# Path-aligned attention, quantised feed-forward, cross-attention and two-of-eight expert routing

A Trainium2 kernel in raw Bass, and a series of changes to it. Each change is traced through the code, then its result is given.

The kernel runs blocks in sequence over 16 tiles of 128 tokens kept in `m.x`: an alignment scan with a backtrack, a quantised feed-forward layer, twelve-head cross-attention, routing, and expert layers whose results are gathered back. In the tile blocks each compute engine has its own stream, built by `pipeline`, which gives every stage a lag in tiles and issues the stages of one turn in the listed order. Most per-tile buffers come in pairs indexed by the tile's parity `p`, and matmul results sit in fixed PSUM banks. Most handovers are semaphores counted in tiles: a wait at `t + 1` asks for tile `t` itself, and a wait at `t - 1` asks that tile `t - 2`, the previous user of the same buffer, is finished. The alignment scan and backtrack are chains of vector instructions, ordered by counters such as `s_scan`, `s_bnd` and `s_hop`.

## The inputs

The reference program's inputs, by name, type and shape:

~~~text
x: float32 [8, 256, 256]
ctx_1024: float32 [8, 77, 256]
g_xattn: float32 [2]
g_ffn: float32 [2]
L0_ffn_ln1_g: float32 [256]
L0_ffn_ln1_b: float32 [256]
L0_ffn_w1: float32 [1024, 256]
L0_ffn_b1: float32 [1024]
L0_ffn_ln2_g: float32 [1024]
L0_ffn_ln2_b: float32 [1024]
L0_ffn_w2: float32 [256, 1024]
L0_ffn_b2: float32 [256]
L1_xattn_tab_g: float32 [256]
L1_xattn_tab_b: float32 [256]
L1_xattn_vid_g: float32 [256]
L1_xattn_vid_b: float32 [256]
L1_xattn_Wq: float32 [256, 768]
L1_xattn_Wk: float32 [256, 768]
L1_xattn_Wv: float32 [256, 768]
L1_xattn_q_g: float32 [768]
L1_xattn_q_b: float32 [768]
L1_xattn_k_g: float32 [768]
L1_xattn_k_b: float32 [768]
L1_xattn_Wo: float32 [768, 256]
L1_xattn_bo: float32 [256]
L1_ffn_W1: float32 [8, 256, 1024]
L1_ffn_b1: float32 [8, 1024]
L1_ffn_W2: float32 [8, 1024, 256]
L1_ffn_b2: float32 [8, 256]
L1_ffn_Wg: float32 [256, 8]
L1_ffn_bg: float32 [8]
~~~

## The kernel

This version passes the check below. Parts that the changes do not touch are left out, as marked.

~~~python
from contextlib import ExitStack
import concourse.bass as bass
from concourse import mybir
F32, F16, BF16 = mybir.dt.float32, mybir.dt.float16, mybir.dt.bfloat16
I32, U32 = mybir.dt.int32, mybir.dt.uint32
ALU = mybir.AluOpType
ACT = mybir.ActivationFunctionType
AX = mybir.AxisListType
P = 128
B, TQ, D = 8, 256, 256
S = 77
TILES = B * TQ // P
KD = D // P
HID = 1024
HT = HID // P
HEADS, DH = 12, 64
INNER = HEADS * DH
PAIRS = INNER // P
NE = 8
LN_EPS = 1e-5
BIG = 1e30
MAGIC = 12582912.0
CH, LAG = 4, 2
CW = TQ // CH
PADR = LAG * (CH - 1)
RING = 12
STEPS = -(-(S + PADR) // RING) * RING
DROWS = PADR + STEPS + (STEPS - S) % 2
GROUP = 4
SLOTS = (2 * B * TQ - NE) // P + NE
# ... lines 31 to 35 left out
    def take(self, parts, cols, dtype=F32, at=None):
        if at is not None:
            self.at = at
        words = cols if dtype in (F32, I32, U32) else cols // 2
        view = self.tensor[0:parts, self.at:self.at + words]
        self.at += words
        assert self.at <= self.tensor.shape[1], self.at
        return view if dtype == F32 else view.bitcast(dtype)
def bcast(vector, parts):
    return vector.rearrange("(o n) -> o n", o=1).broadcast_to([parts, vector.shape[0]])
def allocate(nc, ctx, m):
    def region(name, cols):
        return Region(ctx.enter_context(nc.sbuf_tensor(name, [P, cols], F32)))
    psum = ctx.enter_context(nc.psum_tensor("banks", [P, 8, 512], F32))
# ... lines 50 to 77 left out
def align(nc, ctx, m, a):
    def sem(name):
        return nc.alloc_semaphore(name)
    dist_dram = nc.dram_tensor("dist_dram", [B, DROWS, TQ], F32, kind="Internal").ap()
    cost_dram = nc.dram_tensor("cost_dram", [CH * B, STEPS, CW], F32, kind="Internal").ap()
    jump_dram = nc.dram_tensor("jump_dram", [B, S, TQ], F16, kind="Internal").ap()
# ... lines 84 to 129 left out
    NPAD = PADR // 2 + -(-(DROWS - PADR - S) // 2)
# ... lines 131 to 147 left out
    with nc.Block() as block:
# ... lines 149 to 342 left out
        def _(pe):
# ... lines 344 to 424 left out
            turn_keys(B - 1)
            pe.wait_ge(s_hop, S)
            pe.wait_ge(s_wTc, 4)
            for k in range(2):
# ... lines 429 to 431 left out
        def _(dve):
# ... lines 433 to 438 left out
            for q in range(4):
                dve.wait_ge(s_x[q], 16)
                for t in range(4 * q, 4 * q + 4):
                    dve.bn_stats(stats[:, t, :], m.x[:, t, :]).then_inc(s_st, 1)
                for t in range(4 * q, 4 * q + 4):
                    dve.wait_ge(s_st, t + 1)
                    dve.bn_aggr(mv[:, t, :], stats[:, t, :]).then_inc(s_mv, 1)
            dve.wait_ge(s_const, 4)
            def transposed_context(b):
# ... lines 448 to 450 left out
                dve.tensor_scalar(ctxT[b % 2], m.bank(2 + b % 2)[:, 0, 0:KD * S].rearrange("p (k s) -> p k s", k=KD),
                                  -2.0, None, ALU.mult).then_inc(s_cTc, 1)
            for q in range(4):
                dve.wait_ge(s_r, q + 1)
# ... lines 455 to 475 left out
                dve.tensor_tensor(sq[:, 0, :], sq[:, 0, :], sq[:, 2, :], ALU.mult).then_inc(s_ar, 1)
                dve.wait_ge(s_ar, b + 1)
                dve.tensor_tensor(drow[:, b, :], sq[:, 0, :], sq[:, 1, :], ALU.add).then_inc(s_dr, 1)
            dve.wait_ge(s_init, 6)
            dve.wait_ge(s_dist, 16 * CH)
            to_right = [(p - B) % (CH * B) for p in range(CH * B)]
            def step(base, u, turn_no=0):
                t = base + u
                start = isinstance(base, int) and u == 0
                prev, row = ring[:, (u - 1) % RING, :], ring[:, u, :]
                if not start:
                    dve.wait_ge(s_scan, t)
                    if not (isinstance(base, int) and u < 3):
                        dve.wait_ge(s_bnd, t - 2)
                dve.tensor_tensor(diag, prev[:, 1:CW + 1], prev[:, 0:CW], ALU.min).then_inc(s_min, 1)
                if not start:
                    dve.stream_shuffle(shifted[:, u % 2:u % 2 + 1], prev[:, CW:CW + 1], to_right).then_inc(s_shf, 1)
                dve.wait_ge(s_min, t + 1)
                if not (isinstance(base, int) and u < 2):
                    dve.wait_ge(s_bnd, t - 1)
                if u % GROUP == 0 and not isinstance(base, int):
                    dve.wait_ge(s_cost[u // GROUP], 16 * turn_no)
                dve.tensor_tensor_scan(row[:, 1:CW + 1], diag, dist[:, bass.ds(t, 1), :].rearrange("p t w -> p (t w)"),
                                       first if start else row[:, 0:1], ALU.min, ALU.add).then_inc(s_scan, 1)
                if not start:
                    dve.wait_ge(s_shf, t)
                    dve.tensor_tensor(ring[:, (u + 1) % RING, 0:1], shifted[:, u % 2:u % 2 + 1], floor, ALU.max).then_inc(s_bnd, 1)
            for u in range(RING):
                step(0, u)
            with dve.Fori(1, STEPS // RING) as turn_no:
                for u in range(RING):
                    step(turn_no * RING, u, turn_no)
            for g in range(RING // GROUP):
                dve.wait_ge(s_cost[g], 16 * STEPS // RING)
            for buf in (cost, above):
                dve.memset(buf[:, :, 0:1], BIG).then_inc(s_cm, 1)
            dve.memset(above[0:1, :, 1:W1], BIG).then_inc(s_cm, 1)
            dve.wait_ge(s_cm, 3)
# ... lines 514 to 516 left out
            dve.tensor_tensor(best, up, corner, ALU.min).then_inc(s_F, 1)
            dve.tensor_tensor(turn, corner, up, ALU.is_le).then_inc(s_F, 1)
            dve.wait_ge(s_F, 1)
            dve.tensor_tensor(stay, left, best, ALU.is_ge).then_inc(s_F, 1)
# ... lines 521 to 527 left out
            scan.then_inc(s_F, 1)
            dve.wait_ge(s_F, 6)
            dve.tensor_copy(djump[:, :, 0:1], jump[:, :, 0:1]).then_inc(s_cm, 1)
            dve.tensor_tensor(djump[:, :, 1:TQ], jump[:, :, 1:TQ], jump[:, :, 0:TQ - 1], ALU.subtract)\
               .then_inc(s_F, 1)
            dve.wait_ge(s_djld, 16)
            HOPS = 4
            with dve.Fori(0, (S - 1) // HOPS) as n:
                for u in range(HOPS):
                    here = n * -HOPS + (S - 1 - u)
                    dve.wait_ge(s_hop, n * HOPS + (u + 1))
                    dve.scalar_tensor_tensor(hopjunk, m.iota[0:B, :], path[:, bass.ds(here + 1, 1)],
                                             djump_b[:, bass.ds(here, 1), :].rearrange("p i j -> p (i j)"),
                                             ALU.is_le, ALU.mult,
                                             accum_out=path[:, bass.ds(here, 1)]).then_inc(s_hop, 1)
def pipeline(eng, stages, count, head):
    assert head % 2 == 0
    depth = max(lag for _, lag in stages)
    def turn(k):
        for stage, lag in stages:
            if 0 <= k - lag < count:
                stage(k - lag, (k - lag) % 2)
    for k in range(head):
        turn(k)
    tail = max(head, (count - 2) // 2 * 2)
    if head < tail:
        with eng.Fori(head // 2, tail // 2) as i:
            for u in range(2):
                for stage, lag in stages:
                    stage(i * 2 + (u - lag), (u - lag) % 2)
    for k in range(tail, count + depth):
        turn(k)
# ... lines 560 to 570 left out
def ffn(nc, ctx, m, a):
    def sem(name):
        return nc.alloc_semaphore("f_" + name)
# ... lines 574 to 577 left out
    def pair(cols, dtype=F32, parts=P):
        return [arena.take(parts, cols, dtype) for _ in range(2)]
# ... lines 580 to 588 left out
    HEAD = 8
# ... lines 590 to 592 left out
    def work(t):
        return m.x[:, bass.ds(t, 1), :].rearrange("p t d -> p (t d)")
    with nc.Block() as block:
        @block.sync
        def _(sp):
            for dst, src in ((b1, a["L0_ffn_b1"]), (g2, a["L0_ffn_ln2_g"]), (c2, a["L0_ffn_ln2_b"]), (g1, a["L0_ffn_ln1_g"]),
                             (c1, a["L0_ffn_ln1_b"]), (b2, a["L0_ffn_b2"])):
                sp.dma_start(dst, bcast(src, P)).then_inc(q["ld"], 16)
            sp.dma_start(m.wa.rearrange("p (k n) -> p k n", k=KD),
                         a["L1_xattn_Wq"].rearrange("(k p) n -> p k n", p=P)).then_inc(m.ld_attn, 16)
            sp.dma_start(m.wb.rearrange("p (k n) -> p k n", k=PAIRS),
                         a["L1_xattn_Wo"].rearrange("(k p) n -> p k n", p=P)).then_inc(m.ld_attn, 16)
            for dst, src in ((m.qg, a["L1_xattn_q_g"]), (m.qb, a["L1_xattn_q_b"]), (m.vg, a["L1_xattn_vid_g"]),
                             (m.vb, a["L1_xattn_vid_b"]), (m.bo, a["L1_xattn_bo"])):
                sp.dma_start(dst, bcast(src, P)).then_inc(m.ld_attn, 16)
            sp.dma_start(m.early.tensor[:, :].rearrange("p (e k h) -> p e k h", e=NE, k=KD),
                         a["L1_ffn_W1"].rearrange("e (k p) h -> p e k h", p=P)).then_inc(m.ld_w1, 16)
        @block.gpsimd
        def _(pool):
            wait = Waits(pool, sem("tick_pool"))
            pool.memset(magic, MAGIC).then_inc(q["start"], 1)
            pool.memset(unmagic, -MAGIC).then_inc(q["start"], 1)
            def rstd1(t, p):
                wait(q["mv1"], t + 1, alone=True)
                wait(q["h"], t - 1, alone=True)
                pool.tensor_scalar(r1[p], mv1[p][:, 1:2], 1.0 + LN_EPS, LN_EPS * LN_EPS, ALU.mult,
                                   ALU.add).then_inc(q["v1"], 1)
                wait(q["v1"], t + 1)
                pool.tensor_tensor(r1[p], r1[p], m.power[:, 0:1], ALU.pow).then_inc(q["r1"], 1)
            def mean2(t, p):
                wait(q["g"], t + 1, alone=True)
                wait(q["t2"], t - 1, alone=True)
                pool.tensor_scalar(neg2[p], sum2[p], -1.0 / HID, None, ALU.mult).then_inc(q["neg2"], 1)
            def rstd2(t, p):
                wait(q["sq2"], t + 1, alone=True)
                wait(q["t2"], t - 1, alone=True)
                pool.tensor_scalar(r2[p], sq2[p], 1.0 / HID, LN_EPS, ALU.mult, ALU.add).then_inc(q["v2"], 1)
                wait(q["v2"], t + 1)
                pool.tensor_tensor(r2[p], r2[p], m.power[:, 0:1], ALU.pow).then_inc(q["r2"], 1)
            def affine2(t, p):
                wait(q["t2"], t + 1)
                pool.tensor_tensor(w[p], w[p], g2, ALU.mult).then_inc(q["n2"], 1)
                wait(q["n2"], t + 1)
                pool.tensor_tensor(w[p], w[p], c2, ALU.add).then_inc(q["h2"], 1)
            pipeline(pool, [(mean2, 3), (rstd2, 3), (rstd1, 0), (affine2, 4)], TILES, HEAD)
        @block.scalar
        def _(act):
            wait = Waits(act, sem("tick_act"))
            act.wait_ge(q["start"], 2)
            def scale1(t, p):
                wait(q["sc1"], t + 1)
# ... lines 644 to 653 left out
            def gelu(t, p):
                wait(q["z"], t + 1)
                wait(q["neg2"], t - 1)
                act.activation(z[p], z[p], ACT.Gelu, accum_out=sum2[p]).then_inc(q["g"], 1)
            def square(t, p):
                wait(q["neg2"], t + 1)
                wait(q["v2"], t - 1)
                wait(q["sq2"], t)
                act.activation(junk, z[p], ACT.Square, bias=neg2[p], accum_out=sq2[p]).then_inc(q["sq2"], 1)
            def scale2(t, p):
                wait(q["sc2"], t + 1)
# ... lines 665 to 716 left out
        def _(dve):
            wait = Waits(dve, sem("tick_dve"))
            dve.wait_ge(q["ld"], 96)
            def path_mask(b):
                v0, v1 = (m.vT[:, k, bass.ds(b, 1)] for k in range(2))
                wait(q["mask"], b)
                dve.tensor_scalar(half_mask, m.iota[0:S, :], v0, None, ALU.is_ge).then_inc(q["mhalf"], 1)
                wait(q["mhalf"], b + 1)
                dve.scalar_tensor_tensor(mask, m.iota[0:S, :], v1, half_mask, ALU.is_le, ALU.mult)\
                   .then_inc(q["mask"], 1)
            def next_mask(t, p):
                if p and not (isinstance(t, int) and t == TILES - 1):
                    wait(q["E"], t + 1)
                    path_mask((t + 1) // 2)
            def add_aligned(t, p):
                wait(q["E"], t + 1)
                dve.scalar_tensor_tensor(work(t), m.bank(0)[:, 0, 0:D], m.tanh[:, 0:1], work(t),
# ... lines 734 to 739 left out
            def quant(t, p, k, am, inv, sc, f, src, wscale):
# ... lines 741 to 745 left out
                dve.tensor_tensor(f[p], inv[p], wscale, ALU.mult).then_inc(q["f" + k], 1)
            def norm1(t, p):
                wait(q["r1"], t + 1)
                wait(q["hq"], t - 1)
                wait(q["z"], t - 1)
                dve.scalar_tensor_tensor(h[p], work(t), mv1[p][:, 0:1], g1, ALU.subtract, ALU.mult)\
                   .then_inc(q["t1"], 1)
                wait(q["t1"], t + 1)
                dve.scalar_tensor_tensor(h[p], h[p], r1[p], c1, ALU.mult, ALU.add).then_inc(q["h"], 1)
                wait(q["h"], t + 1)
                quant(t, p, "1", am1, inv1, sc1, f1, h[p], m.wscale[:, 0:1])
            def hidden(t, p):
                wait(q["Z"], t + 1)
                wait(q["f1"], t + 1)
                wait(q["t2"], t - 1)
                dve.scalar_tensor_tensor(z[p], m.bank(2 + 2 * p, 2).rearrange("p n j -> p (n j)"), f1[p], b1,
                                         ALU.mult, ALU.add).then_inc(q["z"], 1)
            def center2(t, p):
                wait(q["neg2"], t + 1)
                wait(q["sq2"], t + 1)
                wait(q["zq"], t - 1)
                wait(q["r2"], t + 1)
                dve.tensor_scalar(w[p], z[p], neg2[p], r2[p], ALU.add, ALU.mult).then_inc(q["t2"], 1)
            def range2(t, p):
                wait(q["h2"], t + 1)
                wait(q["f2"], t - 1)
                quant(t, p, "2", am2, inv2, sc2, f2, w[p], m.wscale[:, 1:2])
            def add_out(t, p):
                wait(q["Y"], t + 1)
                wait(q["f2"], t + 1)
                wait(q["x2"], t)
                dve.scalar_tensor_tensor(out1, m.bank(7)[:, 0, 0:D], f2[p], b2,
                                         ALU.mult, ALU.add).then_inc(q["y"], 1)
                wait(q["y"], t + 1)
                dve.scalar_tensor_tensor(work(t), out1, m.tanh[:, 2:3], work(t), ALU.mult, ALU.add)\
                   .then_inc(q["x2"], 1)
            path_mask(0)
            pipeline(dve, [(hidden, 3), (norm1, 1), (center2, 4), (add_aligned, 0), (next_mask, 0), (range2, 5),
                           (add_out, 6)], TILES, HEAD)
def cap(n):
    return min(n, TILES) if isinstance(n, int) else n
def attention(nc, ctx, m, a):
    def sem(name):
        return ctx.enter_context(nc.semaphore("a_" + name))
    arena = m.arena
    arena.at = 0
    def pair(cols):
        return [arena.take(P, cols) for _ in range(2)]
    h, hT = arena.take(P, D), arena.take(P, D)
    qn, qT, prob, o, oT = pair(INNER), pair(INNER), pair(HEADS * S), pair(INNER), pair(INNER)
    pT = arena.take(S, HEADS * P).rearrange("s (h j) -> s h j", h=HEADS)
    kb = arena.take(P, PAIRS * S).rearrange("p (i s) -> p i s", i=PAIRS)
    out1 = arena.take(P, D)
    st, mv, r = pair(6), pair(2), pair(1)
    spare = m.spare
    m.b2 = spare.take(P, NE * D).rearrange("p (e d) -> p e d", e=NE)
    m.logit = spare.take(P, TILES * NE).rearrange("p (t e) -> p t e", t=TILES)
    m.b1 = spare.take(NE * HT, P)
    wg = spare.take(P, KD * NE).rearrange("p (k e) -> p k e", k=KD)
# ... lines 805 to 807 left out
    m.y_dram = nc.dram_tensor("y_dram", [TILES * P, D], F32, kind="Internal").ap()
    stq, mvq, rq, top, rden = pair(12), pair(2), pair(1), arena.take(P, HEADS), arena.take(P, HEADS)
    wq = m.wa.rearrange("p (k n) -> p k n", k=KD)
    wo = m.wb.rearrange("p (i n) -> p i n", i=PAIRS)
    HALF = INNER // 2
    HEAD = 10
    names = ("st mv v r t1 h xT hT q stq mvq vq rq qg qn qT qTc kb S top sub exp PT PTc PV rden o oT oTc out o1 x3 "
             "qscale ldg sty mvy vy ry y yp yT G lg").split()
    q = {n: sem(n) for n in names}
    st_y = [sem(f"st_y{p}") for p in range(2)]
    s_ps = m.bank(0, 2)[:, :, 0:HEADS // 2 * S]
    q_ps = m.bank(2, 2)[:, :, 0:HALF]
    t_ps = m.bank(4, 2)[:, :, 0:HALF]
    p_ps = m.bank(6, 2)[:, :, 0:HALF]
    PVW = DH + 1
    pv_ps = [m.bank(3)[:, 0, 0:6 * PVW].rearrange("p (h e) -> p h e", h=6),
             m.bank(2)[:, 0, 0:6 * PVW].rearrange("p (h e) -> p h e", h=6)]
    def work(t):
        return m.x[:, bass.ds(t, 1), :].rearrange("p t d -> p (t d)")
    def halves(x):
        return x.rearrange("p (n c) -> p n c", n=2)
    def tile(x, t):
        return x[:, bass.ds(t, 1), :].rearrange("p t d -> p (t d)")
    with nc.Block() as block:
        @block.sync
        def _(sp):
            wait = Waits(sp, sem("tick_sp"))
            for dst, src in ((wg, a["L1_ffn_Wg"].rearrange("(k p) e -> p k e", p=P)), (bg, bcast(a["L1_ffn_bg"], P)),
                             (m.b1, a["L1_ffn_b1"].rearrange("e (k p) -> (e k) p", p=P)),
                             (m.b2.rearrange("p e d -> p (e d)"), bcast(a["L1_ffn_b2"].rearrange("e d -> (e d)"), P))):
                sp.dma_start(dst, src).then_inc(q["ldg"], 16)
            def store(t, p):
                wait(q["y"], t + 1)
                sp.dma_start(m.y_dram[bass.ds(t * P, P), :], y[p]).then_inc(st_y[p], 16)
            pipeline(sp, [(store, 0)], TILES, 6)
            for p in range(2):
                sp.wait_ge(st_y[p], 16 * TILES // 2)
        @block.gpsimd
        def _(pool):
            wait = Waits(pool, sem("tick_pool"))
            def keys(b):
                pool.tensor_copy(kb, m.kT[:, :, bass.ds(b, 1), :].rearrange("p i b s -> p i (b s)"))\
                    .then_inc(q["kb"], 1)
            def rstd(t, p):
                wait(q["mv"], t + 1, alone=True)
                wait(q["h"], t - 1, alone=True)
                pool.tensor_scalar(r[p], mv[p][:, 1:2], 1.0 + LN_EPS, LN_EPS * LN_EPS, ALU.mult, ALU.add)\
                    .then_inc(q["v"], 1)
                wait(q["v"], t + 1)
                pool.tensor_tensor(r[p], r[p], m.power[:, 0:1], ALU.pow).then_inc(q["r"], 1)
            def rstd_q(t, p):
                wait(q["mvq"], t + 1, alone=True)
                wait(q["qn"], t - 1, alone=True)
                pool.tensor_scalar(rq[p], mvq[p][:, 1:2], LN_EPS, None, ALU.add).then_inc(q["vq"], 1)
                wait(q["vq"], t + 1)
                pool.tensor_tensor(rq[p], rq[p], m.power[:, 0:1], ALU.pow).then_inc(q["rq"], 1)
            def next_keys(t, p):
                if p and not (isinstance(t, int) and t == TILES - 1):
                    wait(q["S"], t + 1, alone=True)
                    keys((t + 1) // 2)
            def rstd_y(t, p):
                wait(q["mvy"], t + 1, alone=True)
                wait(q["y"], t - 1, alone=True)
                pool.tensor_scalar(ry[p], mvy[p][:, 1:2], LN_EPS, None, ALU.add).then_inc(q["vy"], 1)
                wait(q["vy"], t + 1)
                pool.tensor_tensor(ry[p], ry[p], m.power[:, 0:1], ALU.pow).then_inc(q["ry"], 1)
            keys(0)
            pipeline(pool, [(rstd, 0), (rstd_q, 2), (next_keys, 3), (rstd_y, 5)], TILES, HEAD)
        @block.scalar
        def _(act):
            wait = Waits(act, sem("tick_act"))
            def copy_x(t, p):
                wait(q["xT"], t + 1)
                wait(q["q"], t)
                act.activation(hT, m.bank(6)[:, 0, 0:D], ACT.Copy).then_inc(q["hT"], 1)
            def copy_q(t, p):
                wait(q["qT"], t + 1)
                wait(q["S"], t - 1)
                act.activation(halves(qT[p]), t_ps, ACT.Copy).then_inc(q["qTc"], 1)
            def exponent(t, p):
                wait(q["sub"], t + 1)
                act.activation(prob[p], prob[p], ACT.Exp).then_inc(q["exp"], 1)
            def copy_p(n):
                def stage(t, p):
                    wait(q["PT"], t * 2 + n + 1)
                    wait(q["PV"], t * 2 - 1 + n)
                    act.activation(halves(pT[:, 6 * n:6 * n + 6, :].rearrange("s h j -> s (h j)")), p_ps[0:S],
                                   ACT.Copy).then_inc(q["PTc"], 1)
                return stage
            def copy_o(t, p):
                wait(q["oT"], t + 1)
                wait(q["out"], t - 1)
                act.activation(halves(oT[p]), t_ps, ACT.Copy).then_inc(q["oTc"], 1)
            def copy_y(t, p):
                wait(q["yp"], t + 1)
                wait(q["xT"], cap(t + 6))
                wait(q["G"], t - 1)
                act.activation(yT[p], m.bank(6)[:, 0, D:2 * D], ACT.Copy).then_inc(q["yT"], 1)
            pipeline(act, [(copy_x, 2), (copy_y, 7), (copy_q, 3), (copy_p(0), 4), (copy_o, 5), (copy_p(1), 4),
                           (exponent, 3)], TILES, HEAD)
        @block.tensor
        def _(pe):
            wait = Waits(pe, sem("tick_pe"))
            pe.wait_ge(m.ld_attn, 112)
            def turn_x(t, p):
                wait(q["h"], t + 1)
                if isinstance(t, int):
                    wait(q["hT"], t)
                wait(q["PTc"], t * 2 - 4)
                for k in range(KD):
                    mm = pe.transpose(m.bank(6)[:, 0, k * P:(k + 1) * P], h[:, k * P:(k + 1) * P], m.ident)
                mm.then_inc(q["xT"], 1)
            def turn_y(t, p):
                wait(q["y"], t + 1)
                wait(q["yT"], t)
                wait(q["PTc"], cap(t + 3) * 2)
                for k in range(KD):
                    mm = pe.transpose(m.bank(6)[:, 0, D + k * P:D + (k + 1) * P], y[p][:, k * P:(k + 1) * P],
                                      m.ident)
                mm.then_inc(q["yp"], 1)
            def logits(t, p):
                if isinstance(t, int) and t == 0:
                    wait(q["ldg"], 64)
                wait(q["yT"], t + 1)
                wait(q["qg"], cap(t + 6))
                wait(q["o"], cap(t + 3) * 2)
                wait(q["lg"], t)
# ... lines 935 to 938 left out
            def query(t, p):
                wait(q["hT"], t + 1)
                if isinstance(t, int):
                    wait(q["qg"], t)
                wait(q["o"], t * 2 - 4)
                for n in range(2):
# ... lines 945 to 948 left out
            def turn_q(t, p):
                wait(q["qn"], t + 1)
                if isinstance(t, int):
                    wait(q["qTc"], t)
                wait(q["oTc"], t - 2)
                for i in range(PAIRS):
                    mm = pe.transpose(t_ps[:, i // 3, i % 3 * P:(i % 3 + 1) * P], qn[p][:, i * P:(i + 1) * P],
                                      m.ident)
                mm.then_inc(q["qT"], 1)
            def scores(t, p):
                b = (t - p) // 2
                wait(q["qTc"], t + 1)
                wait(q["kb"], b + 1)
                wait(q["sub"], t)
                for i in range(HEADS):
                    rows = slice(i % 2 * DH, (i % 2 + 1) * DH)
                    mm = pe.matmul(s_ps[:, i % 2, i // 2 * S:(i // 2 + 1) * S],
                                   qT[p][rows, i // 2 * P:(i // 2 + 1) * P], kb[rows, i // 2, :],
                                   start=True, stop=True)
                mm.then_inc(q["S"], 1)
            def turn_p(n):
                def stage(t, p):
                    wait(q["exp"], t + 1)
                    if not n:
                        wait(q["hT"], cap(t + 3))
                        wait(q["yT"], t - 2)
                    wait(q["PTc"], t * 2 + n)
                    for i in range(6):
                        j = 6 * n + i
                        mm = pe.transpose(p_ps[0:S, i // 3, i % 3 * P:(i % 3 + 1) * P],
                                          prob[p][:, j * S:(j + 1) * S], m.ident)
                    mm.then_inc(q["PT"], 1)
                return stage
            def turn_o(t, p):
                wait(q["o"], t * 2 + 2)
                wait(q["qTc"], cap(t + 3))
                for i in range(PAIRS):
                    mm = pe.transpose(t_ps[:, i // 3, i % 3 * P:(i % 3 + 1) * P], o[p][:, i * P:(i + 1) * P],
                                      m.ident)
                mm.then_inc(q["oT"], 1)
            def output(t, p):
                wait(q["oTc"], t + 1)
                wait(q["qg"], cap(t + 4))
                for i in range(PAIRS):
                    mm = pe.matmul(m.bank(2)[:, 0, 0:D], oT[p][:, i * P:(i + 1) * P], wo[:, i, :],
                                   start=(i == 0), stop=(i == PAIRS - 1))
                mm.then_inc(q["out"], 1)
            def values(n):
                def stage(t, p):
                    b = (t - p) // 2
                    wait(q["PTc"], t * 2 + n + 1)
                    wait(q["qg"], cap(t + 3))
                    if n:
                        wait(q["o1"], t)
                        wait(q["lg"], t - 2)
                    for i in range(6):
                        mm = pe.matmul(pv_ps[n][:, i, :], pT[:, 6 * n + i, :],
                                       m.v[:, bass.ds(b, 1), 2 * i + n, :].rearrange("s b e -> s (b e)"),
                                       start=True, stop=True)
                    mm.then_inc(q["PV"], 1)
                return stage
            pipeline(pe, [(turn_y, 7), (turn_x, 2), (turn_q, 3), (turn_p(0), 4), (query, 2), (turn_o, 5), (scores, 3),
                          (turn_p(1), 4), (logits, 7), (output, 5), (values(0), 4), (values(1), 4)],
                     TILES, HEAD)
        @block.vector
        def _(dve):
            wait = Waits(dve, sem("tick_dve"))
            dve.wait_ge(m.ld_attn, 112)
            dve.tensor_scalar(m.qg, m.qg, DH ** -0.5, None, ALU.mult).then_inc(q["qscale"], 1)
            dve.tensor_scalar(m.qb, m.qb, DH ** -0.5, None, ALU.mult).then_inc(q["qscale"], 1)
            dve.wait_ge(q["qscale"], 2)
            def stats(t, p):
                wait(q["mv"], t - 1, alone=True)
                dve.bn_stats(st[p], work(t)).then_inc(q["st"], 1)
                wait(q["st"], t + 1, alone=True)
                wait(q["r"], t - 1, alone=True)
                dve.bn_aggr(mv[p], st[p]).then_inc(q["mv"], 1)
            def norm(t, p):
                wait(q["r"], t + 1)
                wait(q["xT"], t)
                dve.scalar_tensor_tensor(h, work(t), mv[p][:, 0:1], m.vg, ALU.subtract, ALU.mult)\
                   .then_inc(q["t1"], 1)
                wait(q["t1"], t + 1)
                dve.scalar_tensor_tensor(h, h, r[p], m.vb, ALU.mult, ALU.add).then_inc(q["h"], 1)
            def query_stats(t, p):
                wait(q["q"], t + 1)
                wait(q["mvq"], t - 1)
                for n in range(2):
                    dve.bn_stats(stq[p][:, 6 * n:6 * n + 6], q_ps[:, n, :]).then_inc(q["stq"], 1)
                wait(q["stq"], t * 2 + 2, alone=True)
                wait(q["rq"], t - 1, alone=True)
                dve.bn_aggr(mvq[p], stq[p]).then_inc(q["mvq"], 1)
                wait(q["mvq"], t + 1)
                wait(q["qT"], t - 1)
                dve.scalar_tensor_tensor(halves(qn[p]), q_ps, mvq[p][:, 0:1], halves(m.qg), ALU.subtract,
                                         ALU.mult).then_inc(q["qg"], 1)
            def query_norm(t, p):
                wait(q["rq"], t + 1)
                wait(q["qg"], t + 1)
                dve.scalar_tensor_tensor(qn[p], qn[p], rq[p], m.qb, ALU.mult, ALU.add).then_inc(q["qn"], 1)
            def shift(t, p):
                s4 = s_ps.rearrange("p n (h s) -> p n h s", s=S)
                wait(q["S"], t + 1)
                wait(q["sub"], t)
                dve.tensor_reduce(top.rearrange("p (n h) -> p n h", n=2), s4, AX.X, ALU.max).then_inc(q["top"], 1)
                wait(q["top"], t + 1)
                wait(q["PT"], t * 2 - 2)
                dve.tensor_tensor(prob[p].rearrange("p (n h s) -> p n h s", n=2, s=S), s4,
                                  top.rearrange("p (n h) -> p n h", n=2).unsqueeze(3)
                                  .to_broadcast([P, 2, 6, S]), ALU.subtract).then_inc(q["sub"], 1)
            def average(t, p):
                for n in range(2):
                    wait(q["PV"], t * 2 + n + 1)
                    wait(q["o"], t * 2 + n - 1)
                    dve.reciprocal(rden[:, 6 * n:6 * n + 6], pv_ps[n][:, :, DH]).then_inc(q["rden"], 1)
                    wait(q["rden"], t * 2 + n + 1)
                    wait(q["oT"], t - 1)
                    dve.tensor_tensor(o[p].rearrange("p (h n e) -> p n h e", n=2, e=DH)[:, n],
                                      pv_ps[n][:, :, 0:DH],
                                      rden[:, 6 * n:6 * n + 6].unsqueeze(2).to_broadcast([P, 6, DH]),
                                      ALU.mult).then_inc(q["o"], 1)
            def add_out(t, p):
                wait(q["out"], t + 1)
                wait(q["x3"], t)
                dve.tensor_tensor(out1, m.bank(2)[:, 0, 0:D], m.bo, ALU.add).then_inc(q["o1"], 1)
                wait(q["o1"], t + 1)
                dve.scalar_tensor_tensor(work(t), out1, m.tanh[:, 1:2], work(t), ALU.mult, ALU.add)\
                   .then_inc(q["x3"], 1)
            def stats_y(t, p):
                wait(q["x3"], t + 1, alone=True)
                wait(q["mvy"], t - 1, alone=True)
                dve.bn_stats(sty[p], work(t)).then_inc(q["sty"], 1)
                wait(q["sty"], t + 1, alone=True)
                wait(q["ry"], t - 1, alone=True)
                dve.bn_aggr(mvy[p], sty[p]).then_inc(q["mvy"], 1)
            def norm_y(t, p):
                wait(q["ry"], t + 1)
                wait(q["yp"], t - 1)
                wait(st_y[p], t * 8 - p * 8)
                dve.tensor_scalar(y[p], work(t), mvy[p][:, 0:1], ry[p], ALU.subtract, ALU.mult)\
                   .then_inc(q["y"], 1)
            def keep_logits(t, p):
                if isinstance(t, int) and t == 0:
                    wait(q["ldg"], 64)
                wait(q["G"], t + 1)
                wait(q["out"], cap(t + 3))
                dve.tensor_tensor(tile(m.logit, t), m.bank(2)[:, 0, D:D + NE], bg, ALU.add).then_inc(q["lg"], 1)
            pipeline(dve, [(stats, 0), (query_stats, 2), (norm, 1), (query_norm, 2), (norm_y, 6), (shift, 3),
                           (add_out, 5), (keep_logits, 7), (average, 4), (stats_y, 5)], TILES, HEAD)
def route(nc, ctx, m, a):
    def sem(name):
        return ctx.enter_context(nc.semaphore("r_" + name))
    TE, COPIES = TILES * NE, 2 * TILES
    arena = m.arena
    m.weight = arena.take(P, COPIES, at=0).rearrange("p (c t) -> p c t", c=2)
# ... lines 1104 to 1128 left out
    with nc.Block() as block:
        @block.sync
        def _(sp):
            for e in range(NE):
                sp.dma_start(m.late.tensor[:, e * HT * D:(e + 1) * HT * D].rearrange("p (k d) -> p k d", k=HT),
                             a["L1_ffn_W2"][e].rearrange("(k p) d -> p k d", p=P)).then_inc(m.ld_w2[e], 16)
        @block.gpsimd
        def _(pool):
            pool.memset(ones, 1.0).then_inc(q["const"], 1)
            pool.memset(one, 1.0).then_inc(q["const"], 1)
            pool.wait_ge(q["const"], 2)
            pool.affine_select(out=upper, in_=ones, compare_op=ALU.is_ge, fill=0.0, base=-1,
                               pattern=[[1, P]], channel_multiplier=-1).then_inc(q["const"], 1)
            pool.iota(tokens, [[P, TILES]], base=0, channel_multiplier=1,
                      allow_small_or_imprecise_dtypes=True).then_inc(q["const"], 1)
        @block.scalar
        def _(act):
            act.wait_ge(q["b1T"], 1)
            act.activation(m.b1T.rearrange("p e k -> p (e k)"), m.bank(4)[:, 0, 0:NE * HT], ACT.Copy)\
               .then_inc(q["b1T"], 1)
            act.wait_ge(q["soft"], 2)
            act.activation(prob, prob, ACT.Exp).then_inc(q["e"], 1)
            act.wait_ge(q["soft"], 17)
            act.activation(gap, gap, ACT.Exp).then_inc(q["e"], 1)
        @block.tensor
        def _(pe):
            pe.transpose(m.bank(4)[:, 0, 0:NE * HT], m.b1, m.ident[0:NE * HT, 0:NE * HT]).then_inc(q["b1T"], 1)
            pe.wait_ge(q["const"], 4)
            pe.wait_ge(q["route"], 2)
            pe.matmul(m.bank(5)[:, 0, 0:TE], upper, both.rearrange("p t e -> p (t e)"), start=True, stop=False)
            for t in range(TILES - 1):
                n = TILES - 1 - t
                mm = pe.matmul(m.bank(5)[:, 0, (t + 1) * NE:TE].rearrange("p (t e) -> p t e", e=NE), ones,
                               both[:, t:t + 1, :].to_broadcast([P, n, NE]), start=False, stop=(t == TILES - 2))
            mm.then_inc(q["pe"], 1)
            pe.matmul(m.bank(6)[:, 0, 0:NE], one, used, start=True, stop=True).then_inc(q["pe"], 1)
            pe.wait_ge(q["onehot"], 3)
            for n in range(COPIES):
                mm = pe.matmul(m.bank(7)[:, 0, 0:SLOTS], onlane[:, n, :], inslot[:, n, :],
                               start=(n == 0), stop=(n == COPIES - 1))
            mm.then_inc(q["pe"], 1)
        @block.vector
        def _(dve):
            dve.tensor_reduce(top, logit, AX.X, ALU.max).then_inc(q["soft"], 1)
            dve.wait_ge(q["soft"], 1)
            dve.tensor_tensor(prob, logit, over_e(top), ALU.subtract).then_inc(q["soft"], 1)
            dve.wait_ge(q["e"], 1)
            dve.tensor_reduce(total, prob, AX.X, ALU.add).then_inc(q["soft"], 1)
# ... lines 1177 to 1207 left out
            dve.wait_ge(q["e"], 2)
            dve.tensor_scalar(den, gap, 1.0, None, ALU.add).then_inc(q["soft"], 1)
            dve.wait_ge(q["soft"], 18)
            dve.reciprocal(m.weight[:, 0, :], den).then_inc(q["soft"], 1)
            dve.wait_ge(q["soft"], 19)
            dve.tensor_tensor(m.weight[:, 1, :], gap, m.weight[:, 0, :], ALU.mult).then_inc(q["soft"], 1)
            dve.wait_ge(q["soft"], 20)
            dve.tensor_scalar(m.weight, m.weight, m.tanh[:, 3:4], None, ALU.mult).then_inc(q["soft"], 1)
            dve.wait_ge(q["pe"], 2)
            dve.tensor_scalar(slots, m.bank(6)[:, 0, 0:NE], 1.0 / P, (P - 1.0) / P - 0.5 + 0.5 / P, ALU.mult,
                              ALU.add).then_inc(q["route"], 1)
            dve.wait_ge(q["route"], 3)
            dve.tensor_scalar(slots, slots, MAGIC, None, ALU.add).then_inc(q["route"], 1)
            dve.wait_ge(q["route"], 4)
            dve.tensor_scalar(slots, slots, MAGIC, 1.0, ALU.subtract, ALU.max).then_inc(q["route"], 1)
# ... lines 1223 to 1239 left out
            dve.wait_ge(q["route"], 13)
            dve.tensor_scalar(slot, slot, MAGIC, None, ALU.add).then_inc(q["route"], 1)
            dve.wait_ge(q["route"], 14)
            dve.tensor_scalar(slot, slot, MAGIC, None, ALU.subtract).then_inc(q["route"], 1)
# ... lines 1244 to 1268 left out
def experts(nc, ctx, m, a):
    def sem(name):
        return ctx.enter_context(nc.semaphore("e_" + name))
    arena = m.arena
    arena.at = m.routed_end
    def pair(cols, dtype=F32):
        return [arena.take(P, cols, dtype) for _ in range(2)]
# ... lines 1276 to 1280 left out
    out_dram = nc.dram_tensor("results_dram", [SLOTS * P, D], F32, kind="Internal").ap()
# ... lines 1282 to 1292 left out
        def _(sp):
            wait = Waits(sp, sem("tick_sp"))
            def store(s, p):
                wait(q["res"], s + 1)
                sp.dma_start(out_dram[bass.ds(s * P, P), :], result[p]).then_inc(stored[p], 16)
            pipeline(sp, [(store, 0)], SLOTS, 6)
            sp.wait_ge(stored[0], 16 * ((SLOTS + 1) // 2))
            sp.wait_ge(stored[1], 16 * (SLOTS // 2))
        @block.gpsimd
        def _(pool):
            wait = Waits(pool, sem("tick_pool"))
            def fetch(s, p):
                wait(q["xT"], s - 1, alone=True)
                pool.tensor_copy(col[p], m.token[:, bass.ds(s, 1)]).then_inc(q["col"], 1)
                wait(q["col"], s + 1, alone=True)
                pool.indirect_dma_start(xs[p], None, m.y_dram, bass.IndirectOffsetOnAxis(ap=col[p], axis=0))\
                    .then_inc(ld[p], 16)
            pipeline(pool, [(fetch, 0)], SLOTS, 6)
        @block.scalar
        def _(act):
            wait = Waits(act, sem("tick_act"))
            def copy_x(s, p):
                wait(q["xT"], s + 1)
                wait(q["H"], s)
                act.activation(xT, m.bank(0)[:, 0, 0:D], ACT.Copy).then_inc(q["xTc"], 1)
            def copy_h(s, p):
                wait(q["H"], s + 1)
                wait(q["T"], s)
                act.activation(h.rearrange("p (n j) -> p n j", n=2), h_ps, ACT.Copy).then_inc(q["h"], 1)
            pipeline(act, [(copy_h, 3), (copy_x, 2)], SLOTS, 6)
# ... lines 1323 to 1386 left out
    def work(t):
        return m.x[:, bass.ds(t, 1), :].rearrange("p t d -> p (t d)")
    with nc.Block() as block:
        @block.gpsimd
        def _(pool):
            wait = Waits(pool, sem("tick_pool2"))
            def fetch(t, p):
                wait(q["x2"], t - 1, alone=True)
                pool.tensor_copy(cols[p], m.place[:, bass.ds(t, 1), :].rearrange("p t c -> p (t c)"))\
                    .then_inc(q["cols"], 1)
                wait(q["cols"], t + 1, alone=True)
                for c in range(2):
                    pool.indirect_dma_start(mine[c][p], None, out_dram,
                                            bass.IndirectOffsetOnAxis(ap=cols[p][:, c:c + 1], axis=0))\
                        .then_inc(fetched[c][p], 16)
            pipeline(pool, [(fetch, 0)], TILES, 6)
        @block.vector
        def _(dve):
            wait = Waits(dve, sem("tick_dve2"))
            def add(t, p):
                wait(fetched[0][p], t * 8 - p * 8 + 16)
                dve.scalar_tensor_tensor(work(t), mine[0][p], m.weight[:, 0, bass.ds(t, 1)], work(t), ALU.mult,
                                         ALU.add).then_inc(q["x1"], 1)
                wait(q["x1"], t + 1)
                wait(fetched[1][p], t * 8 - p * 8 + 16)
                dve.scalar_tensor_tensor(work(t), mine[1][p], m.weight[:, 1, bass.ds(t, 1)], work(t), ALU.mult,
                                         ALU.add).then_inc(q["x2"], 1)
            pipeline(dve, [(add, 0)], TILES, 6)
        @block.sync
        def _(sp):
            for n in range(8):
                sp.wait_ge(q["x2"], 2 * n + 2)
                sp.dma_start(out_t[:, 2 * n:2 * n + 2, :], m.x[:, 2 * n:2 * n + 2, :]).then_inc(s_out, 16)
            sp.wait_ge(s_out, 16 * 8)
def build(nc, a):
    with ExitStack() as ctx:
        m = Memory()
        allocate(nc, ctx, m)
        m.ld_attn = ctx.enter_context(nc.semaphore("ld_attn"))
        m.ld_w1 = ctx.enter_context(nc.semaphore("ld_w1"))
        m.ld_w2 = [ctx.enter_context(nc.semaphore(f"ld_w2_{e}")) for e in range(NE)]
# ... lines 1428 to 1435 left out
_INS = ["x", "ctx_1024", "g_xattn", "g_ffn", "L0_ffn_ln1_g", "L0_ffn_ln1_b", "L0_ffn_w1", "L0_ffn_b1",
# ... lines 1437 to 1440 left out
def kernel(**inputs):
# ... lines 1442 to 1446 left out
    for name in _INS:
        array = np.ascontiguousarray(inputs[name])
        arrays[f"in_{name}_dram"] = array
        a[name] = nc.dram_tensor(f"in_{name}_dram", array.shape, mybir.dt.from_np(array.dtype),
                                 kind="ExternalInput").ap()
    a["out"] = nc.dram_tensor("out_dram", [B, TQ, D], F32, kind="ExternalOutput").ap()
# ... lines 1453 to 1456 left out
~~~

## The check

Each version is built for the chip and then run in the instruction-level simulator with its race detector on. The run must end, and the outputs must be finite and agree with the reference within bounds. A version can fail by a data race (a PSUM bank conflict among them), a semaphore race, a deadlock, NaN or inf, wrong values, a read of memory that it has not written, or a refusal by the build. The simulator fills memory that was never written with NaN and refuses most reads of bytes that still belong to an earlier tile.

## Change 1, to the kernel above

~~~diff
--- before.py
+++ after.py
@@ -479,7 +479,7 @@
             dve.wait_ge(s_init, 6)
             dve.wait_ge(s_dist, 16 * CH)
             to_right = [(p - B) % (CH * B) for p in range(CH * B)]
-            def step(base, u, turn_no=0):
+            def step(base, u, turn_no, near):
                 t = base + u
                 start = isinstance(base, int) and u == 0
                 prev, row = ring[:, (u - 1) % RING, :], ring[:, u, :]
@@ -495,16 +495,17 @@
                     dve.wait_ge(s_bnd, t - 1)
                 if u % GROUP == 0 and not isinstance(base, int):
                     dve.wait_ge(s_cost[u // GROUP], 16 * turn_no)
-                dve.tensor_tensor_scan(row[:, 1:CW + 1], diag, dist[:, bass.ds(t, 1), :].rearrange("p t w -> p (t w)"),
+                dve.tensor_tensor_scan(row[:, 1:CW + 1], diag, near[:, u, :],
                                        first if start else row[:, 0:1], ALU.min, ALU.add).then_inc(s_scan, 1)
                 if not start:
                     dve.wait_ge(s_shf, t)
                     dve.tensor_tensor(ring[:, (u + 1) % RING, 0:1], shifted[:, u % 2:u % 2 + 1], floor, ALU.max).then_inc(s_bnd, 1)
             for u in range(RING):
-                step(0, u)
+                step(0, u, 0, dist)
             with dve.Fori(1, STEPS // RING) as turn_no:
+                near = dist[:, bass.ds(turn_no * RING, RING), :]
                 for u in range(RING):
-                    step(turn_no * RING, u, turn_no)
+                    step(turn_no * RING, u, turn_no, near)
             for g in range(RING // GROUP):
                 dve.wait_ge(s_cost[g], 16 * STEPS // RING)
             for buf in (cost, above):
@@ -531,15 +532,14 @@
             dve.tensor_tensor(djump[:, :, 1:TQ], jump[:, :, 1:TQ], jump[:, :, 0:TQ - 1], ALU.subtract)\
                .then_inc(s_F, 1)
             dve.wait_ge(s_djld, 16)
-            HOPS = 4
+            HOPS = 19
             with dve.Fori(0, (S - 1) // HOPS) as n:
-                for u in range(HOPS):
-                    here = n * -HOPS + (S - 1 - u)
-                    dve.wait_ge(s_hop, n * HOPS + (u + 1))
-                    dve.scalar_tensor_tensor(hopjunk, m.iota[0:B, :], path[:, bass.ds(here + 1, 1)],
-                                             djump_b[:, bass.ds(here, 1), :].rearrange("p i j -> p (i j)"),
-                                             ALU.is_le, ALU.mult,
-                                             accum_out=path[:, bass.ds(here, 1)]).then_inc(s_hop, 1)
+                low = n * -HOPS + (S - HOPS)
+                rows, jumps = path[:, bass.ds(low, HOPS + 1)], djump_b[:, bass.ds(low, HOPS), :]
+                for u in reversed(range(HOPS)):
+                    dve.wait_ge(s_hop, n * HOPS + (HOPS - u))
+                    dve.scalar_tensor_tensor(hopjunk, m.iota[0:B, :], rows[:, u + 1:u + 2], jumps[:, u, :],
+                                             ALU.is_le, ALU.mult, accum_out=rows[:, u:u + 1]).then_inc(s_hop, 1)
 def pipeline(eng, stages, count, head):
     assert head % 2 == 0
     depth = max(lag for _, lag in stages)
@@ -764,8 +764,7 @@
                 wait(q["neg2"], t + 1)
                 wait(q["sq2"], t + 1)
                 wait(q["zq"], t - 1)
-                wait(q["r2"], t + 1)
-                dve.tensor_scalar(w[p], z[p], neg2[p], r2[p], ALU.add, ALU.mult).then_inc(q["t2"], 1)
+                dve.scalar_tensor_tensor(w[p], z[p], neg2[p], g2, ALU.add, ALU.mult).then_inc(q["t2"], 1)
             def range2(t, p):
                 wait(q["h2"], t + 1)
                 wait(q["f2"], t - 1)
~~~

The change reads the alignment scan and 19-hop backtrack through windows sliced once per loop turn, and makes `center2` multiply by `g2` instead of `r2`, without the `r2` wait. Two things are to be checked: whether `w[p]` receives `r2[p]` and `g2` exactly once each before `affine2` adds `c2`, and whether `rows` and `jumps` name the same rows of `path` and `djump_b`, in the same order.

`center2` now issues `dve.scalar_tensor_tensor(w[p], z[p], neg2[p], g2, ALU.add, ALU.mult)` and raises `t2`. `affine2`, which the diff leaves alone, waits for that count, runs `pool.tensor_tensor(w[p], w[p], g2, ALU.mult)`, adds `c2` and raises `h2`. Neither stage has `r2[p]` as an operand, although `rstd2` still computes it from the variance. `range2` waits on `h2` and hands `quant` the value `(z + neg2) * g2 * g2 + c2`, where the kernel above hands it `(z + neg2) * r2 * g2 + c2`. So `g2` enters twice and the per-row normalising factor never enters.

In the backtrack `low` is 58 - 19n. At step `u` the hop reads `path` row `low + u + 1` and `djump_b` row `low + u`, and writes `path` row `low + u`. Four trips of 19 go from row 76 down to row 1, and the `s_hop` waits climb from 1 to 76, as the 19 trips of four did. The windows agree. `near[:, u, :]` is row `turn_no * 12 + u`, which is `t`.

The feed-forward output is computed from an unnormalised `w[p]`, so its values are wrong.

Verdict: it gives wrong values.

Result: the version gave wrong values.

~~~text
output 0 (8, 256, 256): relative error 1.998e-01 (under 2e-2 is asked for); farthest at (5, 180, 168): 2.1798465251922607 for 3.6764914989471436
~~~

## Change 2, to the kernel above

~~~diff
--- before.py
+++ after.py
@@ -479,7 +479,7 @@
             dve.wait_ge(s_init, 6)
             dve.wait_ge(s_dist, 16 * CH)
             to_right = [(p - B) % (CH * B) for p in range(CH * B)]
-            def step(base, u, turn_no=0):
+            def step(base, u, turn_no, near):
                 t = base + u
                 start = isinstance(base, int) and u == 0
                 prev, row = ring[:, (u - 1) % RING, :], ring[:, u, :]
@@ -501,10 +501,11 @@
                     dve.wait_ge(s_shf, t)
                     dve.tensor_tensor(ring[:, (u + 1) % RING, 0:1], shifted[:, u % 2:u % 2 + 1], floor, ALU.max).then_inc(s_bnd, 1)
             for u in range(RING):
-                step(0, u)
+                step(0, u, 0, dist)
             with dve.Fori(1, STEPS // RING) as turn_no:
+                near = dist[:, bass.ds(turn_no * RING, RING), :]
                 for u in range(RING):
-                    step(turn_no * RING, u, turn_no)
+                    step(turn_no * RING, u, turn_no, near)
             for g in range(RING // GROUP):
                 dve.wait_ge(s_cost[g], 16 * STEPS // RING)
             for buf in (cost, above):
@@ -531,15 +532,14 @@
             dve.tensor_tensor(djump[:, :, 1:TQ], jump[:, :, 1:TQ], jump[:, :, 0:TQ - 1], ALU.subtract)\
                .then_inc(s_F, 1)
             dve.wait_ge(s_djld, 16)
-            HOPS = 4
+            HOPS = 19
             with dve.Fori(0, (S - 1) // HOPS) as n:
-                for u in range(HOPS):
-                    here = n * -HOPS + (S - 1 - u)
-                    dve.wait_ge(s_hop, n * HOPS + (u + 1))
-                    dve.scalar_tensor_tensor(hopjunk, m.iota[0:B, :], path[:, bass.ds(here + 1, 1)],
-                                             djump_b[:, bass.ds(here, 1), :].rearrange("p i j -> p (i j)"),
-                                             ALU.is_le, ALU.mult,
-                                             accum_out=path[:, bass.ds(here, 1)]).then_inc(s_hop, 1)
+                low = n * -HOPS + (S - HOPS)
+                rows, jumps = path[:, bass.ds(low, HOPS + 1)], djump_b[:, bass.ds(low, HOPS), :]
+                for u in reversed(range(HOPS)):
+                    dve.wait_ge(s_hop, n * HOPS + (HOPS - u))
+                    dve.scalar_tensor_tensor(hopjunk, m.iota[0:B, :], rows[:, u + 1:u + 2], jumps[:, u, :],
+                                             ALU.is_le, ALU.mult, accum_out=rows[:, u:u + 1]).then_inc(s_hop, 1)
 def pipeline(eng, stages, count, head):
     assert head % 2 == 0
     depth = max(lag for _, lag in stages)
@@ -625,7 +625,7 @@
                 pool.tensor_scalar(neg2[p], sum2[p], -1.0 / HID, None, ALU.mult).then_inc(q["neg2"], 1)
             def rstd2(t, p):
                 wait(q["sq2"], t + 1, alone=True)
-                wait(q["t2"], t - 1, alone=True)
+                wait(q["h2"], t - 1, alone=True)
                 pool.tensor_scalar(r2[p], sq2[p], 1.0 / HID, LN_EPS, ALU.mult, ALU.add).then_inc(q["v2"], 1)
                 wait(q["v2"], t + 1)
                 pool.tensor_tensor(r2[p], r2[p], m.power[:, 0:1], ALU.pow).then_inc(q["r2"], 1)
~~~

The change passes `near` to `step`, runs the backtrack in windows of 19 hops, and makes `rstd2` wait on `h2` instead of `t2`. Two things are to be checked: whether `h2` at `t - 1` is reachable when `rstd2` waits and implies `center2` has read `r2[p]`, and whether `rows` and `jumps` address the same `path` and `djump_b` rows with matching `s_hop` counts.

`rstd2` has lag 3 and `affine2` lag 4, both on the pool queue. For tile t, `wait(q["h2"], t - 1, alone=True)` stands in turn t + 3 and asks for `affine2(t - 2)`, issued in turn t + 2. That stage waits for `t2` at t - 1 from `center2(t - 2)`, whose `r2` and `neg2` come from `rstd2(t - 2)` and `mean2(t - 2)` in pool turn t + 1. The count is reachable. `center2(t - 2)` raises `t2` after reading `r2[p]`, and `affine2(t - 2)` raises `h2` only after that `t2`. Tiles t and t - 2 share `p`, so `r2[p]` is rewritten only once its reader has finished.

In the backtrack `low` is 58 - 19n. Step `u` reads `path` row `low + u + 1` and `djump_b` row `low + u`, and writes `path` row `low + u`. From n = 0, `u` = 18 to n = 3, `u` = 0 that is row 76 down to row 1, 76 hops. The wait `n * HOPS + (HOPS - u)` climbs from 1 to 76, one per hop. The scan ignores `near` and still reads row `t` through `bass.ds(t, 1)`.

Verdict: it passes the check.

Result: the version passed the check.

## Change 3, on top of change 2

~~~diff
--- before.py
+++ after.py
@@ -495,7 +495,7 @@
                     dve.wait_ge(s_bnd, t - 1)
                 if u % GROUP == 0 and not isinstance(base, int):
                     dve.wait_ge(s_cost[u // GROUP], 16 * turn_no)
-                dve.tensor_tensor_scan(row[:, 1:CW + 1], diag, dist[:, bass.ds(t, 1), :].rearrange("p t w -> p (t w)"),
+                dve.tensor_tensor_scan(row[:, 1:CW + 1], diag, near[:, u, :],
                                        first if start else row[:, 0:1], ALU.min, ALU.add).then_inc(s_scan, 1)
                 if not start:
                     dve.wait_ge(s_shf, t)
@@ -625,7 +625,7 @@
                 pool.tensor_scalar(neg2[p], sum2[p], -1.0 / HID, None, ALU.mult).then_inc(q["neg2"], 1)
             def rstd2(t, p):
                 wait(q["sq2"], t + 1, alone=True)
-                wait(q["h2"], t - 1, alone=True)
+                wait(q["t2"], t - 1, alone=True)
                 pool.tensor_scalar(r2[p], sq2[p], 1.0 / HID, LN_EPS, ALU.mult, ALU.add).then_inc(q["v2"], 1)
                 wait(q["v2"], t + 1)
                 pool.tensor_tensor(r2[p], r2[p], m.power[:, 0:1], ALU.pow).then_inc(q["r2"], 1)
@@ -794,8 +794,8 @@
     h, hT = arena.take(P, D), arena.take(P, D)
     qn, qT, prob, o, oT = pair(INNER), pair(INNER), pair(HEADS * S), pair(INNER), pair(INNER)
     pT = arena.take(S, HEADS * P).rearrange("s (h j) -> s h j", h=HEADS)
-    kb = arena.take(P, PAIRS * S).rearrange("p (i s) -> p i s", i=PAIRS)
-    out1 = arena.take(P, D)
+    kb = arena.take(P, PAIRS * 2 * S).rearrange("p (i n s) -> p i n s", i=PAIRS, n=2)
+    out1 = m.spare.take(P, D)
     st, mv, r = pair(6), pair(2), pair(1)
     spare = m.spare
     m.b2 = spare.take(P, NE * D).rearrange("p (e d) -> p e d", e=NE)
@@ -811,7 +811,7 @@
     wo = m.wb.rearrange("p (i n) -> p i n", i=PAIRS)
     HALF = INNER // 2
     HEAD = 10
-    names = ("st mv v r t1 h xT hT q stq mvq vq rq qg qn qT qTc kb S top sub exp PT PTc PV rden o oT oTc out o1 x3 "
+    names = ("st mv v r t1 h xT hT k0 q stq mvq vq rq qg qn qT qTc kb S top sub exp PT PTc PV rden o oT oTc out o1 x3 "
              "qscale ldg sty mvy vy ry y yp yT G lg").split()
     q = {n: sem(n) for n in names}
     st_y = [sem(f"st_y{p}") for p in range(2)]
@@ -846,8 +846,12 @@
         def _(pool):
             wait = Waits(pool, sem("tick_pool"))
             def keys(b):
-                pool.tensor_copy(kb, m.kT[:, :, bass.ds(b, 1), :].rearrange("p i b s -> p i (b s)"))\
-                    .then_inc(q["kb"], 1)
+                for n in range(2):
+                    rows = slice(n * DH, (n + 1) * DH)
+                    pool.tensor_copy(kb[rows, :, n, :],
+                                     m.kT[rows, :, bass.ds(b, 1), :].rearrange("p i b s -> p i (b s)"))\
+                        .then_inc(q["kb"], 1)
+                    wait(q["kb"], b * 2 + n + 1, alone=True)
             def rstd(t, p):
                 wait(q["mv"], t + 1, alone=True)
                 wait(q["h"], t - 1, alone=True)
@@ -871,6 +875,8 @@
                 pool.tensor_scalar(ry[p], mvy[p][:, 1:2], LN_EPS, None, ALU.add).then_inc(q["vy"], 1)
                 wait(q["vy"], t + 1)
                 pool.tensor_tensor(ry[p], ry[p], m.power[:, 0:1], ALU.pow).then_inc(q["ry"], 1)
+            pool.memset(kb, 0.0).then_inc(q["k0"], 1)
+            pool.wait_ge(q["k0"], 1)
             keys(0)
             pipeline(pool, [(rstd, 0), (rstd_q, 2), (next_keys, 3), (rstd_y, 5)], TILES, HEAD)
         @block.scalar
@@ -958,12 +964,11 @@
             def scores(t, p):
                 b = (t - p) // 2
                 wait(q["qTc"], t + 1)
-                wait(q["kb"], b + 1)
+                wait(q["kb"], b * 2 + 2)
                 wait(q["sub"], t)
-                for i in range(HEADS):
-                    rows = slice(i % 2 * DH, (i % 2 + 1) * DH)
-                    mm = pe.matmul(s_ps[:, i % 2, i // 2 * S:(i // 2 + 1) * S],
-                                   qT[p][rows, i // 2 * P:(i // 2 + 1) * P], kb[rows, i // 2, :],
+                for i in range(PAIRS):
+                    mm = pe.matmul(s_ps[:, i // 3, i % 3 * 2 * S:(i % 3 + 1) * 2 * S],
+                                   qT[p][:, i * P:(i + 1) * P], kb[:, i, :, :].rearrange("p n s -> p (n s)"),
                                    start=True, stop=True)
                 mm.then_inc(q["S"], 1)
             def turn_p(n):
@@ -1003,7 +1008,7 @@
                         wait(q["lg"], t - 2)
                     for i in range(6):
                         mm = pe.matmul(pv_ps[n][:, i, :], pT[:, 6 * n + i, :],
-                                       m.v[:, bass.ds(b, 1), 2 * i + n, :].rearrange("s b e -> s (b e)"),
+                                       m.v[:, bass.ds(b, 1), 6 * n + i, :].rearrange("s b e -> s (b e)"),
                                        start=True, stop=True)
                     mm.then_inc(q["PV"], 1)
                 return stage
@@ -1071,6 +1076,7 @@
                 wait(q["out"], t + 1)
                 wait(q["x3"], t)
                 dve.tensor_tensor(out1, m.bank(2)[:, 0, 0:D], m.bo, ALU.add).then_inc(q["o1"], 1)
+            def add_x(t, p):
                 wait(q["o1"], t + 1)
                 dve.scalar_tensor_tensor(work(t), out1, m.tanh[:, 1:2], work(t), ALU.mult, ALU.add)\
                    .then_inc(q["x3"], 1)
@@ -1093,8 +1099,8 @@
                 wait(q["G"], t + 1)
                 wait(q["out"], cap(t + 3))
                 dve.tensor_tensor(tile(m.logit, t), m.bank(2)[:, 0, D:D + NE], bg, ALU.add).then_inc(q["lg"], 1)
-            pipeline(dve, [(stats, 0), (query_stats, 2), (norm, 1), (query_norm, 2), (norm_y, 6), (shift, 3),
-                           (add_out, 5), (keep_logits, 7), (average, 4), (stats_y, 5)], TILES, HEAD)
+            pipeline(dve, [(stats, 0), (norm_y, 6), (norm, 1), (query_stats, 2), (query_norm, 2), (shift, 3),
+                           (add_out, 5), (keep_logits, 7), (average, 4), (add_x, 5), (stats_y, 5)], TILES, HEAD)
 def route(nc, ctx, m, a):
     def sem(name):
         return ctx.enter_context(nc.semaphore("r_" + name))
~~~

The change scores two heads per matmul against a zero-padded `kb`, moves `out1` to `m.spare`, splits `add_x` from `add_out`, reorders vector stages, scans through `near`, and restores the `t2` wait. Two things are to be checked: whether `scores`, `values` and `average` agree on which head each column block of `o[p]` holds, and whether the `kb` counts order both half copies before `scores`.

Pair `i` in `scores` writes heads 2i and 2i + 1 to bank `i // 3`, so block h of bank n holds head 6n + h. `values(n)` takes `m.v` at `6 * n + i`, which agrees, and `pv_ps[n][:, h, :]` is head 6n + h. `average` still stores through `o[p].rearrange("p (h n e) -> p n h e", n=2, e=DH)[:, n]`, which is column block 2h + n. In the version it starts from, `values` used `2 * i + n`, so block number and head number were equal there, and `wo` is unchanged.

Now 6n + h equals 2h + n only for n = 0, h = 0 and for n = 1, h = 5. Heads 0 and 11 stay in place. Head 1 lands in block 2, head 6 in block 1, and ten of twelve heads reach `output` against another head's rows of `wo`.

The key counts hold. `k0` orders the memset before `keys(0)`, each `keys(b)` raises `kb` twice, and `wait(q["kb"], b * 2 + 2)` covers both halves. The permuted heads still reach `work(t)` through `add_out` and `add_x`, so the values are wrong.

Verdict: it gives wrong values.

Result: the version gave wrong values.

~~~text
output 0 (8, 256, 256): relative error 5.188e-01 (under 2e-2 is asked for); farthest at (7, 136, 255): -1.0081044435501099 for 2.307778835296631
~~~
